# A change to a kernel

A Trainium2 kernel in raw Bass. Each change is traced through the code before it is run; then its result is given, and at the end why.

## The inputs

The reference program's inputs, by name, type and shape:

~~~text
L0_attn_x: float32 [2, 2048, 256]
L0_attn_norm_w: float32 [256]
L0_attn_in_proj_w: float32 [1024, 256]
L0_attn_conv_w: float32 [512, 4]
L0_attn_conv_b: float32 [512]
L0_attn_x_proj_w: float32 [48, 512]
L0_attn_dt_proj_w: float32 [512, 16]
L0_attn_dt_proj_b: float32 [512]
L0_attn_A_log: float32 [512, 16]
L0_attn_D: float32 [512]
L0_attn_out_proj_w: float32 [256, 512]
L0_ffn_w1_w: float32 [1024, 256]
L0_ffn_w1_s: float32 [1024]
L0_ffn_w2_w: float32 [1024, 256]
L0_ffn_w2_s: float32 [1024]
L0_ffn_h1_w: float32 [1024, 1024]
L0_ffn_h1_s: float32 [1024]
L0_ffn_h2_w: float32 [1024, 1024]
L0_ffn_h2_s: float32 [1024]
L0_ffn_w3_w: float32 [256, 1024]
L0_ffn_w3_s: float32 [256]
~~~

## The kernel

This version passes the check below. Parts that the changes do not touch are left out, as marked.

~~~python
from contextlib import ExitStack
import concourse.bass as bass
from concourse import mybir
ALU = mybir.AluOpType
ACT = mybir.ActivationFunctionType
AX = mybir.AxisListType
F32 = mybir.dt.float32
F32R = mybir.dt.float32r
I32 = mybir.dt.int32
P = 128
T = 256
TT = T // P
# ... lines 13 to 15 left out
class Steps:
    def __init__(self, sem, names):
        self.sem, self.names = sem, list(names)
        self.per_chunk = len(self.names)
    def at(self, chunk, name):
        return chunk * self.per_chunk + (2 * self.per_chunk + self.names.index(name) + 1)
    def piece(self, chunk, index):
        return chunk * (16 * self.per_chunk) + index * 16 + (2 * self.per_chunk + 1) * 16
def build(nc, x, in_proj, x_proj, dt_proj, out_proj, w1, w2, h1, h2, w3, cols, w3_s, out):
    B, L, DM = x.shape
    R, DI = dt_proj.shape
    N = (x_proj.shape[1] - R) // 2
    HID = w1.shape[1]
    CONV = 4
    DT, KM, HM = DI // P, DM // P, HID // P
# ... lines 31 to 33 left out
    at, col_at = 0, {}
# ... lines 35 to 42 left out
    with ctx:
# ... lines 44 to 47 left out
        def sem(name):
            return ctx.enter_context(nc.semaphore(name))
        w_in = sb("w_in", [P, KM, 2 * DI])
        AT_DT, AT_C = 2 * 32, 3 * 32
        XC = AT_C + N
# ... lines 53 to 62 left out
        A = sb("A", [P, DT * N])
        ident = sb("ident", [P, P])
        ones = sb("ones", [P, 1])
        xh = sb("xh", [P, TT, DM])
        u_ext = sb("u_ext", [P, DT, CONV - 1 + T])
        uc = [sb(f"uc{i}", [P, DT, T]) for i in range(2)]
        z = [sb(f"z{i}", [P, DT, T]) for i in range(2)]
        delta = [sb(f"delta{i}", [P, DT, T]) for i in range(2)]
        X = [sb(f"X{i}", [P, DT, T]) for i in range(2)]
        xdbl = sb("xdbl", [XC, T])
        CT = [sb(f"CT{i}", [P, TT, N]) for i in range(2)]
        e_sp = sb("e_sp", [P, DT, T])
        hn = e_sp[:, 0:2, :]
        hT = e_sp[:, 2:4, :]
        dtx = xdbl[AT_DT:AT_DT + R, :]
# ... lines 78 to 84 left out
        S = [sb(f"S{i}", [P, DT, T]) for i in range(3)]
        gate = sb("gate", [P, 1])
        carry = sb("carry", [P, N, DT])
        xt = sb("xt", [P, TT, DM])
        o = sb("o", [P, TT, DM])
        x1_both = sb("x1", [P, 2, TT, DM])
        x1 = [x1_both[:, i, :, :] for i in range(2)]
        xf_hi = sb("xf_hi", [P, KM, T], F32R)
# ... lines 93 to 96 left out
        mr = [sb(f"mr{i}", [P, 2, TT]) for i in range(2)]
        tstat = sb("tstat", [P, TT, 6])
        tmv = sb("tmv", [P, TT, 2])
        tsm = sb("tsm", [P, 10, TT])
        fstat = sb("fstat", [P, TT, 6])
        fmv = sb("fmv", [P, TT, 2])
        fsm = sb("fsm", [P, 5, TT])
# ... lines 104 to 111 left out
        END_PIECES = LAYER_PIECES + TT * HM
        dA = [pb(f"dA{i}", [P, 2, T]) for i in range(2)]
        sT = [pb(f"sT{i}", [P, DI]) for i in range(TT)]
        hP = [pb(f"hP{i}", [P, 2, T]) for i in range(2)]
        fP = [pb(f"fP{i}", [P, 2, T]) for i in range(2)]
        def c_(name, i, n=1):
            return col[:, col_at[name] + i:col_at[name] + i + n]
# ... lines 119 to 153 stand in the diff
        b_in = [Steps(sem(f"b_in{i}"), range(LOADS // 2)) for i in range(2)]
        out_stored = Steps(sem("out_stored"), ["dma"] * 15 + ["landed"])
        tail_piece_in = Steps(sem("tail_piece_in"), range(TAIL_PIECES))
        tail_piece_used = Steps(sem("tail_piece_used"), range(TAIL_PIECES))
        end_piece_in = Steps(sem("end_piece_in"), range(END_PIECES))
        end_piece_used = Steps(sem("end_piece_used"), range(END_PIECES))
# ... lines 160 to 191 left out
        HALVES = 2 * N
# ... lines 193 to 199 left out
        def slot_before(c, par, n):
# ... lines 201 to 203 left out
            for m in range(N - 1, -1, -1):
                if slot(1 - par, m) == slot(par, n):
                    return c - 1, m
        USES = (["yT0", "yT1", "h2_0", "h2_1", "out"] + [f"h2_{m}" for m in range(2, HM)] + ["xfT", "w3"] + [f"{branch}{i}" for i in range(HM // 2) for branch in "ab"] + [f"h1_{m}" for m in range(HM)])
        def ring(par, use):
            return fP[(par + USES.index(use)) % 2]
# ... lines 210 to 218 stand in the diff
                    return end_vec, c - 2, "out"
                if name.startswith("h2"):
                    return end_act, c - 2, name
                if name.startswith("h1"):
                    return tail_act, c - 1, name
                return (tail_act if name[0] == "a" else tail_vec), c - 1, f"{name[0]}{2 * int(name[1:]) + 1}"
# ... lines 225 to 234 left out
        def _(sp):
            start(sp, xh_in, xt_in, out_stored, tail_piece_in, end_piece_in)
# ... lines 237 to 241 left out
            xp = x_proj.rearrange("(k p) n -> p k n", p=P)
# ... lines 243 to 264 left out
            def body(c, par, scan=False, head=False, tail=False, end=False, prepare=False,
# ... lines 266 to 269 left out
                if end:
                    with sp.If(some_lo[0] != 0):
# ... lines 272 to 276 left out
                        for t in range(TT):
# ... lines 278 to 284 left out
                if tail:
# ... lines 286 to 290 left out
                                sp.dma_start(piece, tiles_of(w)[m * 2 + t, 0]).then_inc(tail_piece_in.sem, 16)
                        with sp.Fori(0, HM) as m:
                            for q in range(pairs):
                                sp.wait_ge(tail_piece_used.sem,
                                           tail_piece_used.at(c - 1, 2 * HM) - 1 + q + m * pairs)
                                sp.dma_start(piece, tiles_of(h1)[m, q]).then_inc(tail_piece_in.sem, 16)
# ... lines 297 to 309 stand in the diff
                        load_stage(s)
            iterate(sp, body)
            sp.wait_ge(out_stored.sem, out_stored.at(CHUNKS - 1, "landed"))
        @block.gpsimd
        def _(pool):
            start(pool, head_pool, scan_pool, tail_pool, end_pool)
            pool.memset(w_x[:, :, :], 0.0).then_inc(gaps_clear, 1)
            pool.memset(ones[:, :], 1.0).then_inc(ident_made, 1)
            pool.memset(ident[:, :], 0.0).then_inc(ident_made, 1)
            pool.wait_ge(ident_made, 2)
            pool.affine_select(out=ident[:, :], in_=ident[:, :], compare_op=ALU.not_equal, fill=1.0,
                               base=0, pattern=[[-1, P]], channel_multiplier=1).then_inc(ident_made, 1)
            def front(c, par, n):
# ... lines 323 to 325 left out
                if n == 0:
                    pool.wait_ge(head_pool.sem, head_pool.at(c, "X"))
                before, m = slot_before(c, par, n)
                pool.wait_ge(turn_pe.sem, turn_pe.at(before, f"t{TT - 1}_{m}"))
                pool.wait_ge(carry_act.sem, carry_act.at(before, f"h{m}"))
                row = Bs[:, n // PER_LOAD % 2, n % PER_LOAD, :]
                pool.tensor_tensor(S[slot(par, n)][:, :, :], X[par][:, :, :],
                                   row[:, None, :].broadcast_to([P, DT, T]),
                                   ALU.mult).then_inc(scan_pool.sem, 1)
            def head_step(h, hp, hs):
                if hs == 27:
                    pool.wait_ge(head_vec.sem, head_vec.at(h, "res"))
# ... lines 338 to 345 stand in the diff
                half = slice(0, HM // 2)
# ... lines 347 to 352 stand in the diff
                if hs == 0:
# ... lines 354 to 359 stand in the diff
                    n = hs // 2
                    if scan and hs % 2 == 1 and n + 2 < N:
                        front(c, par, n + 2)
                    if end:
                        end_step(c - 2, par, hs)
                    if tail:
                        tail_step(c - 1, 1 - par, hs)
                    if head:
                        head_step(c + 1, 1 - par, hs)
                    if head and hs >= HALVES - 2:
# ... lines 370 to 372 left out
        def _(pe):
            start(pe, head_pe, turn_pe, tail_pe, end_pe, tail_piece_used, end_piece_used)
# ... lines 375 to 377 left out
            def products(dst, lhs, rhs, k):
                for i in range(k):
                    mm = pe.matmul(dst, lhs(i), rhs(i), start=(i == 0), stop=(i == k - 1))
                return mm
            def split_products(dst, w, cols_, hi, lo, k, used, landed, chunk, piece):
                for i in range(k):
                    if piece is None:
                        pe.matmul(dst, w[:, i, cols_], hi[:, i, :], start=(i == 0), stop=False)
                        mm = pe.matmul(dst, w[:, i, cols_], lo[:, i, :], start=False, stop=(i == k - 1))
                    else:
                        if i % 2 == 0:
                            pe.wait_ge(landed.sem, landed.piece(chunk, piece + i // 2))
                        part = w_piece[:, (i % 2) * P:(i % 2 + 1) * P]
                        pe.matmul(dst, part, hi[:, i, :].bitcast(F32), start=(i == 0), stop=False)
                        mm = pe.matmul(dst, part, lo[:, i, :].bitcast(F32), start=False, stop=(i == k - 1))
                        if i % 2 == 1:
                            mm.then_inc(used.sem, 1)
                if piece is not None:
                    pe.wait_ge(used.sem, used.at(chunk, piece + k // 2 - 1))
                    mm = pe.nop()
                return mm
            def turn(c, par, n, t):
                if t == 0:
                    pe.wait_ge(scan_vec.sem, scan_vec.at(c, f"d23_{n}"))
                if n > 0:
                    pe.wait_ge(acc_vec.sem, acc_vec.at(c, f"y{t}_{n - 1}"))
                else:
                    pe.wait_ge(acc_vec.sem, acc_vec.at(c - 1, f"y{t}_{N - 1}"))
                for d in range(DT):
                    mm = pe.transpose(sT[t][:, d * P:(d + 1) * P], S[slot(par, n)][:, d, t * P:(t + 1) * P],
                                      ident[:, :])
                mm.then_inc(turn_pe.sem, 1)
# ... lines 410 to 416 stand in the diff
                                              ident[:, :])
                    mm.then_inc(head_pe.sem, 1)
                if 10 <= hs < 14:
# ... lines 420 to 449 stand in the diff
                    pe.wait_ge(tail_vec.sem, tail_vec.at(f, "xf_lo"))
                steps, chunk, reader = last_reader(f + 1, name)
                pe.wait_ge(steps.sem, steps.at(chunk, reader))
                for t in range(2):
                    m = 2 * i + t
                    mm = split_products(ring(1 - fp, name)[:, t, :], (w_1, w_2)[which], slice(m * P, (m + 1) * P),
                                        xfT_hi, xfT_lo, KM, tail_piece_used, tail_piece_in, f,
                                        4 * i + 2 * which + t if stream else None)
                mm.then_inc(tail_pe.sem, 1)
            def hidden1(f, fp, m, stream):
                if m == 0:
                    pe.wait_ge(tail_pool.sem, tail_pool.at(f, "lo0_0"))
                    pe.wait_ge(tail_vec.sem, tail_vec.at(f, "lo0_1"))
# ... lines 463 to 465 left out
                split_products(ring(1 - fp, f"h1_{m}")[:, 0, :], w_h1, slice(m * P, (m + 1) * P), Ghi, Glo, HM,
                               tail_piece_used, tail_piece_in, f, piece if stream else None).then_inc(tail_pe.sem, 1)
            def hidden2(g, gp, m, stream, tail):
                if m == 0:
                    pe.wait_ge(end_pool.sem, end_pool.at(g, "lo1_0"))
# ... lines 471 to 475 left out
            def last_product(g, gp, stream, tail):
                pe.wait_ge(end_pool.sem, end_pool.at(g, "lo2_0"))
# ... lines 478 to 480 left out
                for t in range(TT):
                    dst = ring(gp, "w3")[:, t, :]
                    tok = slice(t * P, (t + 1) * P)
                    for k in range(HM):
                        if not stream:
                            pe.matmul(dst, Ghi[:, k, tok], w_3[:, k, :], start=(k == 0), stop=False)
                            mm = pe.matmul(dst, Glo[:, k, tok], w_3[:, k, :], start=False, stop=(k == HM - 1))
# ... lines 488 to 492 left out
                if stream:
                    pe.wait_ge(end_piece_used.sem, end_piece_used.at(g, END_PIECES - 1))
                    mm = pe.nop()
                mm.then_inc(end_pe.sem, 1)
            def tail_step(f, fp, hs):
                if hs == 2:
                    for i in range(2):
                        steps, chunk, name = last_reader(f + 1, f"yT{i}")
                        pe.wait_ge(steps.sem, steps.at(chunk, name))
                        for t in range(TT):
                            pe.wait_ge(acc_vec.sem, acc_vec.at(f, f"y{t}_{N - 1}"))
                            for d in range(2):
                                mm = pe.transpose(ring(1 - fp, f"yT{i}")[:, d, t * P:(t + 1) * P],
# ... lines 506 to 512 stand in the diff
                        mm = products(ring(1 - fp, "out")[:, t, :], lambda k: z[fp][:, k, t * P:(t + 1) * P],
                                      lambda k: w_out[:, k, :], DT)
                    mm.then_inc(tail_pe.sem, 1)
                if hs == 13:
                    pe.wait_ge(tail_act.sem, tail_act.at(f, "xf"))
                    steps, chunk, name = last_reader(f + 1, "xfT")
                    pe.wait_ge(steps.sem, steps.at(chunk, name))
                    for k in range(KM):
                        for t in range(TT):
                            mm = pe.transpose(ring(1 - fp, "xfT")[:, k, t * P:(t + 1) * P],
                                              o[:, t, k * P:(k + 1) * P], ident[:, :])
                    mm.then_inc(tail_pe.sem, 1)
                if 15 <= hs < 19:
                    with pe.If(some_lo[0] != 0):
                        for which in range(2):
                            branch(f, fp, which, hs - 15, True)
                    with pe.Else():
                        for which in range(2):
                            branch(f, fp, which, hs - 15, False)
# ... lines 532 to 547 left out
            def body(c, par, scan=False, head=False, tail=False, end=False, prepare=False,
                     seq_start=None, head_seq_start=None, j=None):
                for hs in range(HALVES):
# ... lines 551 to 563 left out
                    for s in stages_at(c, hs - 1):
                        pe.wait_ge(stage_marked, s + 1)
                        for i in range(2):
                            mm = pe.matmul(counts, ones[:, :], staging[s % 3][:, i * 2 * T:(i + 1) * 2 * T],
                                           start=(s == 0 and i == 0), stop=(s == len(STAGES) - 1 and i == 1))
                        mm.then_inc(stage_counted, 1)
# ... lines 570 to 574 left out
        def _(act):
            start(act, head_act, decay_act, carry_act, tail_act, end_act, b_stored, b_in[0], b_in[1])
            for landed in b_in:
                act.sem_inc(landed.sem, 30 * (LOADS // 2))
            act.wait_ge(cols_in, 16)
            act.preload_act_table_set(LN_EXP)
            act.activation(A[:, :], c_("A_log", 0, DT * N), ACT.Exp).then_inc(A_made, 1)
            act.wait_ge(A_made, 1)
            act.mul(A[:, :], A[:, :], -1.0).then_inc(A_made, 1)
            act.wait_ge(A_made, 2)
            def round_stage(s):
                w, src, k = STAGES[s]
                n = SC // src.shape[1]
                act.wait_ge(stage_in[s % 3], 16 * (s // 3 + 1))
# ... lines 589 to 595 stand in the diff
                else:
                    act.wait_ge(scan_vec.sem, scan_vec.at(c - 1, f"{read}{N - 1}"))
                for i in range(2):
                    d = 2 * half + i
                    a = act.activation(dA[half][:, i, :], delta[par][:, d, :], ACT.Exp,
                                       scale=A[:, d * N + n:d * N + n + 1])
                a.then_inc(decay_act.sem, 1)
            def keep(c, par, n):
                act.wait_ge(scan_vec.sem, scan_vec.at(c, f"d23_{n}"))
                act.copy(carry[:, n, :], S[slot(par, n)][:, :, T - 1]).then_inc(carry_act.sem, 1)
            def store_B(h, hp):
                act.wait_ge(head_act.sem, head_act.at(h, "dtx"))
                for landed in b_in:
                    act.wait_ge(landed.sem, landed.piece(h - 2, LOADS // 2 - 1))
                act.dma_start(b_rows[hp, :].rearrange("(n t) -> n t", n=N), xdbl[0:N, :]).then_inc(b_stored.sem, 16)
            def load_B(h, hp, q):
                if q == 0:
                    act.wait_ge(b_stored.sem, b_stored.at(h, "landed"))
# ... lines 614 to 621 left out
            def normed(dst, src, sm, r):
                for t in range(TT):
                    a = act.activation(dst[:, t, :], src[:, t, :], ACT.Identity,
                                       scale=sm[:, r, t:t + 1], bias=sm[:, r + 1, t:t + 1])
                return a
            def head_step(h, hp, hs):
                if hs in (3, 5):
                    i, src, w = (1, 0, "w") if hs == 3 else (2, 6, "w2")
                    act.wait_ge(head_vec.sem, head_vec.at(h, w))
                    act.activation(hsm[:, src + 1, :], hsm[:, src, :], ACT.Ln).then_inc(head_act.sem, 1)
                    act.wait_ge(head_act.sem, head_act.at(h, f"ln{i}"))
                    act.activation(hsm[:, src + 2, :], hsm[:, src + 1, :], ACT.Exp,
                                   scale=-0.5).then_inc(head_act.sem, 1)
                if hs == 7:
                    act.wait_ge(head_vec.sem, head_vec.at(h, "nmr12"))
                    act.wait_ge(head_pool.sem, head_pool.at(h - 1, "log1p"))
                    normed(hn, xh, hsm, 12).then_inc(head_act.sem, 1)
                if hs == 9:
                    act.wait_ge(head_pe.sem, head_pe.at(h, "hT"))
                    for k in range(KM):
                        a = act.activation(hT[:, k, :], hP[0][:, k, :], ACT.Copy, scale=c_("norm_w", k))
                    a.then_inc(head_act.sem, 1)
# ... lines 644 to 657 stand in the diff
                    act.wait_ge(head_pe.sem, head_pe.at(h, "xp"))
                    act.wait_ge(head_pe.sem, head_pe.at(h - 1, "cT"))
                    act.wait_ge(b_stored.sem, b_stored.at(h - 1, "landed"))
# ... lines 661 to 703 stand in the diff
                    act.activation(tsm[:, src + 1, :], tsm[:, src, :], ACT.Ln).then_inc(tail_act.sem, 1)
                    act.wait_ge(tail_act.sem, tail_act.at(f, f"{s}_ln"))
                    act.activation(tsm[:, src + 2, :], tsm[:, src + 1, :], ACT.Exp,
                                   scale=-0.5).then_inc(tail_act.sem, 1)
                if hs == 8:
                    act.wait_ge(tail_vec.sem, tail_vec.at(f, "o_nmr"))
                    normed(o, o, tsm, 3).then_inc(tail_act.sem, 1)
                if hs == 12:
                    act.wait_ge(tail_vec.sem, tail_vec.at(f, "x_nmr"))
                    normed(o, x1[fp], tsm, 8).then_inc(tail_act.sem, 1)
                if hs == 14:
                    act.wait_ge(tail_pe.sem, tail_pe.at(f, "xfT"))
                    act.copy(xfT_hi, ring(1 - fp, "xfT")[:, :, :]).then_inc(tail_act.sem, 1)
                if 15 <= hs < 19:
                    if hs == 15:
                        act.wait_ge(end_pool.sem, end_pool.at(f - 1, "lo2_0"))
                        act.wait_ge(end_vec.sem, end_vec.at(f - 1, "lo2_1"))
                    i = hs - 15
                    act.wait_ge(tail_pe.sem, tail_pe.at(f, f"a{i}"))
                    for t in range(2):
                        m = 2 * i + t
                        act.activation(Rw[:, m, :], ring(1 - fp, f"a{i}")[:, t, :], ACT.Copy,
                                       scale=c_("w1_s", m)).then_inc(tail_act.sem, 1)
# ... lines 727 to 730 left out
                if 24 <= hs < 32:
                    m = hs - 24
                    if m == 0:
                        act.wait_ge(tail_pool.sem, tail_pool.at(f, "lo0_0"))
                        act.wait_ge(tail_vec.sem, tail_vec.at(f, "lo0_1"))
                    act.wait_ge(tail_pe.sem, tail_pe.at(f, f"h1_{m}"))
                    act.activation(Rw[:, m, :], ring(1 - fp, f"h1_{m}")[:, 0, :], ACT.Copy,
                                   scale=c_("h1_s", m)).then_inc(tail_act.sem, 1)
# ... lines 739 to 749 left out
            def end_step(g, gp, hs):
                if 4 <= hs < 12:
                    m = hs - 4
                    if m == 0:
                        act.wait_ge(end_pool.sem, end_pool.at(g, "lo1_0"))
                        act.wait_ge(end_vec.sem, end_vec.at(g, "lo1_1"))
                    act.wait_ge(end_pe.sem, end_pe.at(g, f"h2_{m}"))
                    act.activation(Rw[:, m, :], ring(gp, f"h2_{m}")[:, 0, :], ACT.Copy,
                                   scale=c_("h2_s", m)).then_inc(end_act.sem, 1)
# ... lines 759 to 766 left out
                    act.wait_ge(end_vec.sem, end_vec.at(g, "nmr"))
# ... lines 768 to 794 left out
        def _(dve):
# ... lines 796 to 841 left out
                    dve.wait_ge(head_act.sem, head_act.at(c, "ct"))
# ... lines 843 to 848 left out
            def head_step(h, hp, hs, first):
                if hs == 3:
                    dve.wait_ge(xh_in.sem, xh_in.at(h, "landed"))
                    stats(head_vec, h, ("x_stats", "x_aggr"), xh, hstat, hmv, hsm[:, 0, :])
                if hs == 4:
                    r1 = hsm[:, 3, :]
                    dve.wait_ge(head_act.sem, head_act.at(h, "ex1"))
                    newton(head_vec, h, ("n1", "n2", "r1"), hsm, 0, r1)
                    dve.tensor_tensor(hsm[:, 5, :], r1, r1, ALU.mult).then_inc(head_vec.sem, 1)
                    dve.wait_ge(head_vec.sem, head_vec.at(h, "q1"))
                    dve.tensor_tensor(hsm[:, 5, :], hsm[:, 5, :], hmv[:, :, 1], ALU.mult).then_inc(head_vec.sem, 1)
                    dve.wait_ge(head_vec.sem, head_vec.at(h, "q2"))
                    dve.tensor_scalar(hsm[:, 6, :], hsm[:, 5, :], RMS_EPS, None, ALU.add).then_inc(head_vec.sem, 1)
                    minus_mean(hsm[:, 4, :], hmv, r1).then_inc(head_vec.sem, 1)
                if hs == 6:
                    dve.wait_ge(head_act.sem, head_act.at(h, "ex2"))
                    newton(head_vec, h, ("m1", "m2", "r2"), hsm, 6, hsm[:, 9, :])
                    dve.tensor_tensor(hsm[:, 12, :], hsm[:, 3, :], hsm[:, 9, :], ALU.mult).then_inc(head_vec.sem, 1)
                    dve.tensor_copy(mr[hp][:, :, :], hsm[:, 3:5, :])
                    dve.wait_ge(head_vec.sem, head_vec.at(h, "r12"))
                    minus_mean(hsm[:, 13, :], hmv, hsm[:, 12, :]).then_inc(head_vec.sem, 1)
                if hs == 10:
                    ahead, last = u_ext[:, :, 0:CONV - 1], u_ext[:, :, T:T + CONV - 1]
                    if isinstance(first, bool):
                        if first:
                            dve.memset(ahead, 0.0).then_inc(head_vec.sem, 1)
                        else:
                            dve.tensor_copy(ahead, last).then_inc(head_vec.sem, 1)
                    else:
                        with dve.If(first):
# ... lines 879 to 905 stand in the diff
                dve.tensor_copy(Ghi[:, high, :], Rw[:, high, :]).then_inc(steps.sem, 1)
                dve.wait_ge(steps.sem, steps.at(c, hi))
                dve.tensor_tensor(Glo[:, high, :], Rw[:, high, :], Ghi[:, high, :].bitcast(F32),
                                  ALU.subtract).then_inc(steps.sem, 1)
            def split_input(f, fp):
                dve.wait_ge(tail_act.sem, tail_act.at(f, "xf_hi"))
                dve.wait_ge(end_pe.sem, end_pe.at(f - 1, "w3"))
                dve.tensor_tensor(xfT_lo, ring(1 - fp, "xfT")[:, :, :], xfT_hi.bitcast(F32),
                                  ALU.subtract).then_inc(tail_vec.sem, 1)
            def tail_step(f, fp, hs, head):
                if hs == 2:
# ... lines 917 to 939 stand in the diff
                    dve.wait_ge(tail_act.sem, tail_act.at(f, "o_ex"))
# ... lines 941 to 950 stand in the diff
                    newton(tail_vec, f, ("x_n1", "x_n2", "x_r"), tsm, 5, tsm[:, 8, :])
                    minus_mean(tsm[:, 9, :], tmv, tsm[:, 8, :]).then_inc(tail_vec.sem, 1)
# ... lines 953 to 959 stand in the diff
                        dve.tensor_scalar((X[fp], e_sp)[m // DT][:, m % DT, :], ring(1 - fp, f"b{i}")[:, t, :],
                                          c_("w2_s", m), None, ALU.mult).then_inc(tail_vec.sem, 1)
                if hs == 20:
                    dve.wait_ge(tail_act.sem, tail_act.at(f, "silu0"))
                    dve.wait_ge(tail_vec.sem, tail_vec.at(f, f"b{HM - 1}"))
                    dve.tensor_tensor(Rw[:, low, :], Rw[:, low, :], X[fp][:, :, :], ALU.mult).then_inc(tail_vec.sem, 1)
                    dve.wait_ge(tail_act.sem, tail_act.at(f, "silu1"))
                    dve.tensor_tensor(Rw[:, high, :], Rw[:, high, :], e_sp[:, :, :], ALU.mult).then_inc(tail_vec.sem, 1)
                    dve.wait_ge(end_pe.sem, end_pe.at(f - 1, "w3"))
                    split_high(tail_vec, f, "gated1", tail_vec, "hi0_1")
            def end_step(g, gp, hs):
                if hs == 1:
                    split_high(tail_act, g, "gelu1_1", end_vec, "hi1_1")
                if hs == 13:
                    split_high(end_act, g, "gelu2_1", end_vec, "hi2_1")
                if hs == 15:
                    dve.wait_ge(end_pe.sem, end_pe.at(g, "w3"))
                    dve.tensor_tensor(o[:, :, :], ring(gp, "w3")[:, :, :],
                                      s_3[:, None, :].broadcast_to([P, TT, DM]), ALU.mult).then_inc(end_vec.sem, 1)
                    dve.wait_ge(end_vec.sem, end_vec.at(g, "out"))
                    stats(end_vec, g, ("stats", "aggr"), o, fstat, fmv, fsm[:, 0, :])
                if hs == 17:
# ... lines 982 to 990 stand in the diff
                    with dve.If(seq_start):
                        dve.wait_ge(carry_act.sem, carry_act.at(c - 1, f"h{N - 1}"))
                        dve.memset(carry[:, :, :], 0.0).then_inc(carry_clear, 1)
                    with dve.Else():
                        dve.memset(gate[:, :], 0.0).then_inc(carry_clear, 1)
                    dve.wait_ge(carry_clear, j + 2)
                for hs in range(HALVES):
# ... lines 998 to 1000 left out
                    if hs % 2 == 0:
                        if scan and n >= 2:
                            gather(c, par, n - 2, 1)
                        if tail and n == 0:
                            gather(c - 1, 1 - par, N - 2, 1)
                    else:
                        if scan and n >= 1:
                            gather(c, par, n - 1, 0)
                        if tail and n == 0:
                            gather(c - 1, 1 - par, N - 1, 0)
# ... lines 1011 to 1030 left out
def kernel(**inputs):
# ... lines 1032 to 1037 left out
    A, F = "L0_attn_", "L0_ffn_"
# ... lines 1039 to 1059 left out
~~~

## The check

Each version is built for the chip and then run in the instruction-level simulator with its race detector on. The run must end, and the outputs must be finite and agree with the reference within bounds. A version can fail by a data race, a semaphore race, a deadlock, NaN or inf, wrong values, a read of memory that it has not written, or a refusal by the build. The simulator fills memory that was never written with NaN and refuses most reads of bytes that still belong to an earlier tile.

## Change 1, to the kernel above

~~~diff
--- before.py
+++ after.py
@@ -119,35 +119,35 @@
         head_vec = Steps(sem("head_vec"),
                          ["x_stats", "x_aggr", "w", "n1", "n2", "r1", "q1", "q2", "w2", "nmr1",
                           "m1", "m2", "r2", "r12", "nmr12", "halo", "tap0", "tap1", "tap2",
-                          "t1", "res", "delta"])
+                          "t1", "res"])
         scan_vec = Steps(sem("scan_vec"),
                          [f"{k}{n}" for n in range(N) for k in ("d01_", "d23_")])
         acc_vec = Steps(sem("acc_vec"), [f"y{t}_{n}" for n in range(N) for t in range(TT)])
         tail_vec = Steps(sem("tail_vec"),
-                         ["y_d0", "y_d1", "yz", "o_mul", "o_add", "o_stats", "o_aggr", "o_w", "o_n1", "o_n2",
-                          "o_r", "o_nmr", "x1", "x_stats", "x_aggr", "x_w", "x_n1", "x_n2", "x_r",
+                         ["y_d0", "y_d1", "yz0", "yz1", "o_add", "o_stats", "o_aggr", "o_w", "o_n1", "o_n2",
+                          "o_r", "o_nmr", "x_stats", "x_aggr", "x_w", "x_n1", "x_n2", "x_r",
                           "x_nmr", "xf_lo"] + [f"b{m}" for m in range(HM)] + ["gated0", "gated1", "hi0_1", "lo0_1"])
         end_vec = Steps(sem("end_vec"),
                         ["hi1_1", "lo1_1", "hi2_1", "lo2_1", "out", "stats", "aggr", "w", "n1", "n2", "r",
-                         "nmr", "sum"])
+                         "nmr"])
         head_act = Steps(sem("head_act"),
-                         ["ln1", "ex1", "ln2", "ex2", "hn", "hT", "u0", "u1", "cbase", "silu", "z0", "z1",
-                          "dtx", "v0", "v1", "e", "ct", "l"])
+                         ["ln1", "ex1", "ln2", "ex2", "hn", "hT", "z0", "z1", "u0", "u1", "cbase", "silu0", "silu1",
+                          "zs", "dtx", "ct", "v0", "v1", "e", "l"])
         decay_act = Steps(sem("decay_act"), [f"{k}{n}" for n in range(N) for k in ("e01_", "e23_")])
         carry_act = Steps(sem("carry_act"), [f"h{n}" for n in range(N)])
         tail_act = Steps(sem("tail_act"),
-                         ["o_ln", "o_ex", "o_norm", "x_ln", "x_ex", "xf", "xf_hi"] + [f"a{m}" for m in range(HM)]
+                         ["o_base", "o_ln", "o_ex", "o_norm", "x_ln", "x_ex", "xf", "xf_hi"] + [f"a{m}" for m in range(HM)]
                          + ["silu0", "silu1", "hi0_0"] + [f"h1_{m}" for m in range(HM)] + ["gelu1_0", "hi1_0", "gelu1_1"])
         end_act = Steps(sem("end_act"), [f"h2_{m}" for m in range(HM)] + ["gelu2_0", "hi2_0", "gelu2_1", "ln", "ex", "norm"])
-        head_pe = Steps(sem("head_pe"), ["hT", "u0", "u1", "z0", "z1", "xp", "d0", "d1", "cT"])
+        head_pe = Steps(sem("head_pe"), ["hT", "z0", "z1", "u0", "u1", "xp", "cT", "d0", "d1"])
         turn_pe = Steps(sem("turn_pe"), [f"t{t}_{n}" for n in range(N) for t in range(TT)])
         tail_pe = Steps(sem("tail_pe"),
                         ["yT0", "yT1", "out", "xfT"] + [f"{branch}{i}" for i in range(HM // 2) for branch in "ab"] + [f"h1_{m}" for m in range(HM)])
         end_pe = Steps(sem("end_pe"), [f"h2_{m}" for m in range(HM)] + ["w3"])
-        head_pool = Steps(sem("head_pool"), ["log1p", "X"])
+        head_pool = Steps(sem("head_pool"), ["log1p", "delta", "X"])
         scan_pool = Steps(sem("scan_pool"), [f"dBu{n}" for n in range(N)])
-        tail_pool = Steps(sem("tail_pool"), ["lo0_0"])
-        end_pool = Steps(sem("end_pool"), ["lo1_0", "lo2_0"])
+        tail_pool = Steps(sem("tail_pool"), ["x1", "lo0_0"])
+        end_pool = Steps(sem("end_pool"), ["lo1_0", "lo2_0", "sum"])
         xh_in = Steps(sem("xh_in"), ["dma"] * 15 + ["landed"])
         xt_in = Steps(sem("xt_in"), ["dma"] * 15 + ["landed"])
         b_stored = Steps(sem("b_stored"), ["dma"] * 15 + ["landed"])
@@ -210,9 +210,9 @@
         def last_reader(c, use, tail=True, end=True):
             def reader(c, name):
                 if name[:2] == "yT":
-                    return tail_vec, c - 1, f"y_d{name[2]}"
+                    return tail_vec, c - 1, f"yz{name[2]}"
                 if name == "out":
-                    return tail_vec, c - 1, "o_mul"
+                    return tail_vec, c - 1, "o_add"
                 if name == "xfT":
                     return tail_vec, c - 1, "xf_lo"
                 if name == "w3":
@@ -297,13 +297,13 @@
                     with sp.Else():
                         sp.nop()
                 if end:
-                    sp.wait_ge(end_vec.sem, end_vec.at(c - 2, "sum"))
+                    sp.wait_ge(end_pool.sem, end_pool.at(c - 2, "sum"))
                     sp.dma_start(x_out[c - 2], x1[par][:, :, :]).then_inc(out_stored.sem, 16)
                 if head and not (isinstance(c, int) and c + 2 >= CHUNKS):
                     sp.wait_ge(head_act.sem, head_act.at(c + 1, "hn"))
                     sp.dma_start(xh[:, :, :], x_in[c + 2]).then_inc(xh_in.sem, 16)
                 if scan:
-                    sp.wait_ge(tail_vec.sem, tail_vec.at(c - 1, "x1"))
+                    sp.wait_ge(tail_pool.sem, tail_pool.at(c - 1, "x1"))
                     sp.dma_start(xt[:, :, :], x_in[c]).then_inc(xt_in.sem, 16)
                 if prepare:
                     for s in range(3, len(STAGES)):
@@ -338,8 +338,12 @@
                     pool.wait_ge(head_act.sem, head_act.at(h, "l"))
                     pool.tensor_tensor(X[hp][:, :, :], X[hp][:, :, :], e_sp[:, :, :],
                                        ALU.add).then_inc(head_pool.sem, 1)
+                    pool.wait_ge(head_act.sem, head_act.at(h, "v1"))
+                    pool.wait_ge(head_pool.sem, head_pool.at(h, "log1p"))
+                    pool.tensor_tensor(delta[hp][:, :, :], delta[hp][:, :, :], X[hp][:, :, :],
+                                       ALU.add).then_inc(head_pool.sem, 1)
                 if hs == 29:
-                    pool.wait_ge(head_vec.sem, head_vec.at(h, "delta"))
+                    pool.wait_ge(head_pool.sem, head_pool.at(h, "delta"))
                     pool.tensor_tensor(X[hp][:, :, :], delta[hp][:, :, :], uc[hp][:, :, :],
                                        ALU.mult).then_inc(head_pool.sem, 1)
             def low_half(act_steps, c, name):
@@ -347,6 +351,10 @@
                 pool.wait_ge(act_steps.sem, act_steps.at(c, name))
                 return pool.tensor_tensor(Glo[:, half, :], Rw[:, half, :], Ghi[:, half, :].bitcast(F32), ALU.subtract)
             def tail_step(f, fp, hs):
+                if hs == 8:
+                    pool.wait_ge(tail_act.sem, tail_act.at(f, "o_norm"))
+                    pool.wait_ge(out_stored.sem, out_stored.at(f - 2, "landed"))
+                    pool.tensor_tensor(x1[fp][:, :, :], xt[:, :, :], o[:, :, :], ALU.add).then_inc(tail_pool.sem, 1)
                 if hs == 21:
                     low_half(tail_act, f, "hi0_0").then_inc(tail_pool.sem, 1)
             def end_step(g, gp, hs):
@@ -354,6 +362,9 @@
                     low_half(tail_act, g, "hi1_0").then_inc(end_pool.sem, 1)
                 if hs == 12:
                     low_half(end_act, g, "hi2_0").then_inc(end_pool.sem, 1)
+                if hs == 19:
+                    pool.wait_ge(end_act.sem, end_act.at(g, "norm"))
+                    pool.tensor_tensor(x1[gp][:, :, :], x1[gp][:, :, :], o[:, :, :], ALU.add).then_inc(end_pool.sem, 1)
             def body(c, par, scan=False, head=False, tail=False, end=False, prepare=False,
                      seq_start=None, head_seq_start=None, j=None):
                 for hs in range(HALVES):
@@ -410,7 +421,8 @@
             def head_step(h, hp, hs):
                 if hs == 8:
                     pe.wait_ge(head_act.sem, head_act.at(h, "hn"))
-                    pe.wait_ge(head_act.sem, head_act.at(h - 1, "ct"))
+                    pe.wait_ge(head_act.sem, head_act.at(h - 1, "l"))
+                    pe.wait_ge(head_vec.sem, head_vec.at(h - 1, "res"))
                     for k in range(KM):
                         for t in range(TT):
                             mm = pe.transpose(hP[0][:, k, t * P:(t + 1) * P], hn[:, t, k * P:(k + 1) * P],
@@ -420,30 +432,30 @@
                     q = hs - 10
                     if q == 0:
                         pe.wait_ge(head_act.sem, head_act.at(h, "hT"))
-                        pe.wait_ge(head_act.sem, head_act.at(h - 1, "v1"))
-                    else:
-                        pe.wait_ge(head_act.sem, head_act.at(h, ("hT", "u0", "u1")[q - 1]))
+                    elif q >= 2:
+                        pe.wait_ge(head_act.sem, head_act.at(h, ("z0", "z1")[q - 2]))
                     for d in range(2):
-                        m = 2 * q + d
+                        m = (2 * q + d + DT) % (2 * DT)
                         mm = products(hP[(q + 1) % 2][:, d, :], lambda k: w_in[:, k, m * P:(m + 1) * P],
                                       lambda k: hT[:, k, :], KM)
                     mm.then_inc(head_pe.sem, 1)
                 if hs == 20:
-                    pe.wait_ge(head_act.sem, head_act.at(h, "z0"))
+                    pe.wait_ge(head_act.sem, head_act.at(h, "silu1"))
                     products(hP[1][0:XC, 0, :], lambda k: w_x[:, k, :], lambda k: uc[hp][:, k, :],
                              DT).then_inc(head_pe.sem, 1)
                 if hs == 22:
                     pe.wait_ge(head_act.sem, head_act.at(h, "dtx"))
+                    for t in range(TT):
+                        mm = pe.transpose(hP[1][:, 1, t * XC:(t + 1) * XC], xdbl[:, t * P:(t + 1) * P],
+                                          ident[0:XC, 0:XC])
+                    mm.then_inc(head_pe.sem, 1)
                     for q in range(2):
+                        if q == 1:
+                            pe.wait_ge(head_act.sem, head_act.at(h, "ct"))
                         for d in range(2):
                             m = 2 * q + d
                             mm = pe.matmul(hP[q][:, d, :], w_dt[:, m * P:(m + 1) * P], dtx, start=True, stop=True)
                         mm.then_inc(head_pe.sem, 1)
-                if hs == 25:
-                    pe.wait_ge(head_act.sem, head_act.at(h, "v0"))
-                    for t in range(TT):
-                        mm = pe.transpose(hP[0][:, t, 0:XC], xdbl[:, t * P:(t + 1) * P], ident[0:XC, 0:XC])
-                    mm.then_inc(head_pe.sem, 1)
             def branch(f, fp, which, i, stream):
                 name = f"{'ab'[which]}{i}"
                 if name == "a0":
@@ -506,7 +518,7 @@
                                                   acc[:, t, (2 * i + d) * P:(2 * i + d + 1) * P], ident[:, :])
                         mm.then_inc(tail_pe.sem, 1)
                 if hs == 4:
-                    pe.wait_ge(tail_vec.sem, tail_vec.at(f, "yz"))
+                    pe.wait_ge(tail_vec.sem, tail_vec.at(f, "yz1"))
                     steps, chunk, name = last_reader(f + 1, "out")
                     pe.wait_ge(steps.sem, steps.at(chunk, name))
                     for t in range(TT):
@@ -589,7 +601,7 @@
                 act.copy(w[:, k:k + n, :], staging[s % 3].rearrange("p (k n) -> p k n", k=n)).then_inc(stage_hi, 1)
             def front(c, par, n, half):
                 if half == 0 and n == 0:
-                    act.wait_ge(head_vec.sem, head_vec.at(c, "delta"))
+                    act.wait_ge(head_pool.sem, head_pool.at(c, "delta"))
                 read = ("d01_", "d23_")[half]
                 if n >= 1:
                     act.wait_ge(scan_vec.sem, scan_vec.at(c, f"{read}{n - 1}"))
@@ -644,14 +656,20 @@
                 if hs in (11, 12):
                     q = hs - 11
                     if q == 0:
+                        act.wait_ge(tail_pe.sem, tail_pe.at(h - 2, "out"))
+                    act.wait_ge(head_pe.sem, head_pe.at(h, f"z{q}"))
+                    act.copy(z[hp][:, 2 * q:2 * q + 2, :], hP[(q + 1) % 2][:, :, :]).then_inc(head_act.sem, 1)
+                if hs in (13, 14):
+                    q = hs - 13
+                    if q == 0:
                         act.wait_ge(head_vec.sem, head_vec.at(h, "halo"))
                     act.wait_ge(head_pe.sem, head_pe.at(h, f"u{q}"))
                     act.copy(u_ext[:, 2 * q:2 * q + 2, CONV - 1:], hP[(q + 1) % 2][:, :, :]).then_inc(head_act.sem, 1)
-                if hs == 13:
+                if hs == 14:
                     act.wait_ge(head_act.sem, head_act.at(h, "u1"))
-                    act.wait_ge(tail_pe.sem, tail_pe.at(h - 2, "out"))
                     for d in range(DT):
-                        a = act.activation(uc[hp][:, d, :], u_ext[:, d, CONV - 1:], ACT.Identity,
+                        u = hP[(d // 2 + 1) % 2][:, d % 2, :]
+                        a = act.activation(u, u, ACT.Identity,
                                            scale=c_("conv_w", d * CONV + CONV - 1), bias=c_("conv_b", d))
                     a.then_inc(head_act.sem, 1)
                 if hs == 21:
@@ -661,43 +679,51 @@
                     act.copy(xdbl[:, :], hP[1][0:XC, 0, :]).then_inc(head_act.sem, 1)
                 if hs == 22:
                     store_B(h, hp)
+                if hs == 22:
+                    act.wait_ge(head_pe.sem, head_pe.at(h, "cT"))
+                    act.wait_ge(acc_vec.sem, acc_vec.at(h - 2, f"y{TT - 1}_{N - 1}"))
+                    act.copy(CT[hp][:, :, :], hP[1][:, 1, 0:TT * XC].rearrange("p (t n) -> p t n", t=TT)[:, :, AT_C:XC])\
+                       .then_inc(head_act.sem, 1)
                 if hs in (23, 24):
                     q = hs - 23
-                    if q == 0:
-                        act.wait_ge(tail_vec.sem, tail_vec.at(h - 2, "gated1"))
                     act.wait_ge(head_pe.sem, head_pe.at(h, f"d{q}"))
                     for i in range(2):
                         d = 2 * q + i
-                        act.activation(e_sp[:, d, :], hP[q][:, i, :], ACT.Abs, bias=c_("dt_b", d))
-                        a = act.activation(delta[hp][:, d, :], hP[q][:, i, :], ACT.Relu, bias=c_("dt_b", d))
+                        act.activation(delta[hp][:, d, :], hP[q][:, i, :], ACT.Relu, bias=c_("dt_b", d))
+                        a = act.activation(hP[q][:, i, :], hP[q][:, i, :], ACT.Abs, bias=c_("dt_b", d))
                     a.then_inc(head_act.sem, 1)
                 if hs == 24:
                     act.wait_ge(head_act.sem, head_act.at(h, "v1"))
-                    act.activation(e_sp[:, :, :], e_sp[:, :, :], ACT.Exp, scale=-1.0).then_inc(head_act.sem, 1)
+                    for q in range(2):
+                        a = act.activation(hP[q][:, :, :], hP[q][:, :, :], ACT.Exp, scale=-1.0)
+                    a.then_inc(head_act.sem, 1)
                 if hs in (24, 28):
                     load_B(h, hp, (hs - 24) // 4)
-                if hs == 26:
-                    act.wait_ge(head_pe.sem, head_pe.at(h, "cT"))
-                    act.wait_ge(acc_vec.sem, acc_vec.at(h - 2, f"y{TT - 1}_{N - 1}"))
-                    act.copy(CT[hp][:, :, :], hP[0][:, :, AT_C:XC]).then_inc(head_act.sem, 1)
-                    act.wait_ge(head_vec.sem, head_vec.at(h, "res"))
-                    act.activation(e_sp[:, :, :], e_sp[:, :, :], ACT.Ln, bias=1.0).then_inc(head_act.sem, 1)
+                if hs == 25:
+                    act.wait_ge(head_act.sem, head_act.at(h, "e"))
+                    act.wait_ge(tail_vec.sem, tail_vec.at(h - 2, "gated1"))
+                    for q in range(2):
+                        a = act.activation(e_sp[:, 2 * q:2 * q + 2, :], hP[q][:, :, :], ACT.Ln, bias=1.0)
+                    a.then_inc(head_act.sem, 1)
             def silus(h, hp, f, fp, head, tail):
                 if head:
                     act.wait_ge(head_vec.sem, head_vec.at(h, "tap2"))
-                    act.activation(uc[hp][:, :, :], uc[hp][:, :, :], ACT.Silu).then_inc(head_act.sem, 1)
-                    act.wait_ge(head_pe.sem, head_pe.at(h, "z0"))
-                    act.activation(z[hp][:, 0:2, :], hP[1][:, :, :], ACT.Silu).then_inc(head_act.sem, 1)
+                    for q in range(2):
+                        act.activation(uc[hp][:, 2 * q:2 * q + 2, :], hP[(q + 1) % 2][:, :, :],
+                                       ACT.Silu).then_inc(head_act.sem, 1)
+                    act.wait_ge(head_act.sem, head_act.at(h, "z1"))
+                    act.activation(z[hp][:, :, :], z[hp][:, :, :], ACT.Silu).then_inc(head_act.sem, 1)
                 if tail:
                     act.wait_ge(tail_act.sem, tail_act.at(f, f"a{HM - 1}"))
                     for i in range(2):
                         half = slice(i * HM // 2, (i + 1) * HM // 2)
                         act.activation(Rw[:, half, :], Rw[:, half, :], ACT.Silu).then_inc(tail_act.sem, 1)
-                if head:
-                    act.wait_ge(head_pe.sem, head_pe.at(h, "z1"))
-                    act.activation(z[hp][:, 2:4, :], hP[0][:, :, :], ACT.Silu).then_inc(head_act.sem, 1)
                 act.preload_act_table_set(LN_EXP)
             def tail_step(f, fp, hs):
+                if hs == 3:
+                    act.wait_ge(xt_in.sem, xt_in.at(f, "landed"))
+                    act.wait_ge(end_pool.sem, end_pool.at(f - 2, "sum"))
+                    normed(o, xt, mr[fp], 0).then_inc(tail_act.sem, 1)
                 if hs in (7, 10):
                     s, src = ("o", 0) if hs == 7 else ("x", 5)
                     act.wait_ge(tail_vec.sem, tail_vec.at(f, f"{s}_w"))
@@ -879,27 +905,27 @@
                             dve.memset(ahead, 0.0).then_inc(head_vec.sem, 1)
                         with dve.Else():
                             dve.tensor_copy(ahead, last).then_inc(head_vec.sem, 1)
-                if hs in (14, 15, 16):
-                    k = hs - 14
+                if hs in (15, 16, 17):
+                    k = hs - 15
                     if k == 0:
                         dve.wait_ge(head_act.sem, head_act.at(h, "cbase"))
                     else:
                         dve.wait_ge(head_vec.sem, head_vec.at(h, f"tap{k - 1}"))
                     for d in range(DT):
-                        a = dve.scalar_tensor_tensor(uc[hp][:, d, :], u_ext[:, d, k:k + T],
-                                                     c_("conv_w", d * CONV + k), uc[hp][:, d, :], ALU.mult, ALU.add)
+                        u = hP[(d // 2 + 1) % 2][:, d % 2, :]
+                        a = dve.scalar_tensor_tensor(u, u_ext[:, d, k:k + T], c_("conv_w", d * CONV + k), u,
+                                                     ALU.mult, ALU.add)
                     a.then_inc(head_vec.sem, 1)
                 if hs == 25:
                     dve.wait_ge(head_act.sem, head_act.at(h, "e"))
-                    dve.tensor_scalar(X[hp][:, :, :], e_sp[:, :, :], 1.0, -1.0,
-                                      ALU.add, ALU.add).then_inc(head_vec.sem, 1)
+                    for q in range(2):
+                        a = dve.tensor_scalar(X[hp][:, 2 * q:2 * q + 2, :], hP[q][:, :, :], 1.0, -1.0, ALU.add, ALU.add)
+                    a.then_inc(head_vec.sem, 1)
                     dve.wait_ge(head_vec.sem, head_vec.at(h, "t1"))
-                    dve.tensor_tensor(X[hp][:, :, :], e_sp[:, :, :], X[hp][:, :, :],
-                                      ALU.subtract).then_inc(head_vec.sem, 1)
-                if hs == 28:
-                    dve.wait_ge(head_pool.sem, head_pool.at(h, "log1p"))
-                    dve.tensor_tensor(delta[hp][:, :, :], delta[hp][:, :, :], X[hp][:, :, :],
-                                      ALU.add).then_inc(head_vec.sem, 1)
+                    for q in range(2):
+                        a = dve.tensor_tensor(X[hp][:, 2 * q:2 * q + 2, :], hP[q][:, :, :],
+                                              X[hp][:, 2 * q:2 * q + 2, :], ALU.subtract)
+                    a.then_inc(head_vec.sem, 1)
             low, high = slice(0, HM // 2), slice(HM // 2, HM)
             def split_high(before, c, name, steps, hi):
                 dve.wait_ge(before.sem, before.at(c, name))
@@ -917,23 +943,18 @@
                     for i in range(2):
                         dve.wait_ge(tail_pe.sem, tail_pe.at(f, f"yT{i}"))
                         for d in (2 * i, 2 * i + 1):
-                            a = dve.scalar_tensor_tensor(uc[fp][:, d, :], uc[fp][:, d, :], c_("D", d),
-                                                         ring(1 - fp, f"yT{i}")[:, d % 2, :], ALU.mult, ALU.add)
+                            y = ring(1 - fp, f"yT{i}")[:, d % 2, :]
+                            a = dve.scalar_tensor_tensor(y, uc[fp][:, d, :], c_("D", d), y, ALU.mult, ALU.add)
                         a.then_inc(tail_vec.sem, 1)
-                    dve.wait_ge(tail_vec.sem, tail_vec.at(f, "y_d1"))
-                    dve.tensor_tensor(z[fp][:, :, :], uc[fp][:, :, :], z[fp][:, :, :],
-                                      ALU.mult).then_inc(tail_vec.sem, 1)
+                    for i in range(2):
+                        dve.wait_ge(tail_vec.sem, tail_vec.at(f, f"y_d{i}"))
+                        dve.tensor_tensor(z[fp][:, 2 * i:2 * i + 2, :], ring(1 - fp, f"yT{i}")[:, :, :],
+                                          z[fp][:, 2 * i:2 * i + 2, :], ALU.mult).then_inc(tail_vec.sem, 1)
                 if hs == 6:
-                    dve.wait_ge(xt_in.sem, xt_in.at(f, "landed"))
+                    dve.wait_ge(tail_act.sem, tail_act.at(f, "o_base"))
                     dve.wait_ge(tail_pe.sem, tail_pe.at(f, "out"))
-                    for t in range(TT):
-                        a = dve.scalar_tensor_tensor(o[:, t, :], xt[:, t, :], mr[fp][:, 0, t:t + 1],
-                                                     ring(1 - fp, "out")[:, t, :], ALU.mult, ALU.add)
-                    a.then_inc(tail_vec.sem, 1)
-                    dve.wait_ge(tail_vec.sem, tail_vec.at(f, "o_mul"))
-                    for t in range(TT):
-                        a = dve.tensor_scalar(o[:, t, :], o[:, t, :], mr[fp][:, 1, t:t + 1], None, ALU.add)
-                    a.then_inc(tail_vec.sem, 1)
+                    dve.tensor_tensor(o[:, :, :], ring(1 - fp, "out")[:, :, :], o[:, :, :],
+                                      ALU.add).then_inc(tail_vec.sem, 1)
                     dve.wait_ge(tail_vec.sem, tail_vec.at(f, "o_add"))
                     stats(tail_vec, f, ("o_stats", "o_aggr"), o, tstat, tmv, tsm[:, 0, :])
                 if hs == 7:
@@ -941,10 +962,7 @@
                     newton(tail_vec, f, ("o_n1", "o_n2", "o_r"), tsm, 0, tsm[:, 3, :])
                     minus_mean(tsm[:, 4, :], tmv, tsm[:, 3, :]).then_inc(tail_vec.sem, 1)
                 if hs == 9:
-                    dve.wait_ge(tail_act.sem, tail_act.at(f, "o_norm"))
-                    dve.wait_ge(out_stored.sem, out_stored.at(f - 2, "landed"))
-                    dve.tensor_tensor(x1[fp][:, :, :], xt[:, :, :], o[:, :, :], ALU.add).then_inc(tail_vec.sem, 1)
-                    dve.wait_ge(tail_vec.sem, tail_vec.at(f, "x1"))
+                    dve.wait_ge(tail_pool.sem, tail_pool.at(f, "x1"))
                     stats(tail_vec, f, ("x_stats", "x_aggr"), x1[fp], tstat, tmv, tsm[:, 5, :])
                 if hs == 11:
                     dve.wait_ge(tail_act.sem, tail_act.at(f, "x_ex"))
@@ -953,7 +971,7 @@
                 if 16 <= hs < 20:
                     i = hs - 16
                     if 2 * i == HM // 2 and head:
-                        dve.wait_ge(head_pe.sem, head_pe.at(f + 2, "z1"))
+                        dve.wait_ge(head_pe.sem, head_pe.at(f + 2, "u1"))
                     dve.wait_ge(tail_pe.sem, tail_pe.at(f, f"b{i}"))
                     for t in range(2):
                         m = 2 * i + t
@@ -982,9 +1000,6 @@
                     dve.wait_ge(end_act.sem, end_act.at(g, "ex"))
                     newton(end_vec, g, ("n1", "n2", "r"), fsm, 0, fsm[:, 3, :])
                     minus_mean(fsm[:, 4, :], fmv, fsm[:, 3, :]).then_inc(end_vec.sem, 1)
-                if hs == 19:
-                    dve.wait_ge(end_act.sem, end_act.at(g, "norm"))
-                    dve.tensor_tensor(x1[gp][:, :, :], x1[gp][:, :, :], o[:, :, :], ALU.add).then_inc(end_vec.sem, 1)
             def body(c, par, scan=False, head=False, tail=False, end=False, prepare=False,
                      seq_start=None, head_seq_start=None, j=None):
                 if seq_start is not None:
~~~

### Trace

1. Hunks in order.
 - Step lists: `delta` moves to `head_pool`, `x1` to `tail_pool`, `sum` to `end_pool`; `yz0/yz1`, `silu0/silu1`, `zs` and `o_base` are added; `head_act` and `head_pe` are reordered.
 - `last_reader`: names `yz0/yz1` and `o_add`.
 - SP: waits for the moved `sum` and `x1`.
 - Pool: gains the adds for `delta`, `x1` and `sum`.
 - PE: z products before u; `cT` into `hP[1][:, 1]`; `hs == 8` waits for `l` and `res`.
 - ACT: copies z; `cbase`, Abs and Exp work in place in `hP`; `ct` at 22, Ln at 25; `o_base` at tail 3.
 - DVE: taps in `hP`; `t1` and `res` read `hP`; `y_d` in place in the ring; `o_add` is one add.

2. Does each increment order match its list?
 - ACT runs ln1, ex1, ln2, ex2, hn, hT, z0 (11), z1 (12), u0 (13), u1 and cbase (14), silu0, silu1, zs, dtx (21), ct (22), v0 (23), v1 and e (24), l (25): the list exactly.
 - PE runs hT, z0, z1, u0, u1, xp, cT, d0, d1: the same.
 - Pool head: log1p, delta, X. Pool tail: x1 (8), lo0_0 (21). Pool end: lo1_0, lo2_0, sum (19).
 - DVE tail: y_d0, y_d1, yz0, yz1, o_add. The counts agree.

3. The u/z swap, with DT = 4. `m = (2 * q + d + DT) % (2 * DT)` gives 4,5 / 6,7 / 0,1 / 2,3 for q = 0..3, in banks hP[1], hP[0], hP[1], hP[0]. Is a bank reused early? q=1 takes hP[0] after `hT`, already awaited at q=0; q=2 waits `z0`, q=3 waits `z1`. The first write of the chunk waits `l` and `res` of h-1. All four reuses are covered.

4. `cbase`: for d=0,1 `u` is in hP[1], for d=2,3 in hP[0], matching u0 and u1. ACT waits for `u1`, so both copies out are complete. DVE taps wait `cbase` and then the preceding tap. Each has one PSUM input, and the fp32 output into PSUM is legal. The silus wait `tap2`; `xp` waits `silu1`, after which neither bank has a pending reader.

5. Could z or uc be overwritten early? z[hp] and uc[hp] still belong to h-2 until its product. `act.wait_ge(tail_pe.sem, tail_pe.at(h - 2, "out"))` now stands at hs 11, before the first z copy, and `out` itself waits `yz1`. The later uc write follows on ACT. Closed.

6. `cT`: XC = 96 + 16 = 112, and 2·112 = 224 columns fit the 256 of `hP[1][:, 1, :]`. `xp` in row 0 has been read, since `dtx` is awaited. `d0` goes to hP[0] while ACT reads hP[1]; `d1` waits `ct`. Can PE waiting on `ct` form a cycle? ACT needs `cT`, incremented before that wait, and an h-2 accumulator step gathered at hs 1. The visible lines give no cycle; the PE body's scan lines are left out.

7. `v0`, `v1`, `e`: Relu reads hP[q], then Abs overwrites it. No other engine is there. Exp waits `v1`, covering both banks.

8. After `e`, who touches hP? DVE at 25:
 `dve.wait_ge(head_act.sem, head_act.at(h, "e"))`, then `t1` reads hP[0] and hP[1], and `res` reads both again.
 ACT at 25: `act.wait_ge(head_act.sem, head_act.at(h, "e"))` and `gated1` of h-2, then Ln reads hP[0] and hP[1].
 Does anything order ACT's reads against DVE's? The former Ln waited `head_vec.at(h, "res")`; that wait was removed. `gated1` comes from hs 20, before `t1`. DVE waits for no `l`.
 PE waits for `l` and `res` separately in the next head, and Pool joins them at 27, both after the reads.
 So each 2 KiB bank is open to both engines from the same `e` on.

9. Is read against read harmless? The bytes do not change. The Trainium skill's PSUM page says, however, that two engines on one bank and quadrant at once raise `PSUM_COLLISION`, with ScalarE-read against VectorE-read included and wrong data returned. Both instructions span all four quadrants. In the first head, with h = 0, `gated1` of chunk -2 is met by the starting count, so nothing there separates them either. This is an unordered bank conflict.

10. DVE tail: `y_d0` overwrites yT0 in its ring bank, `yz0` waits for it, and z is the other, SBUF, input. The new `last_reader` entries name the final readers `yz0`, `yz1` and `o_add`. PE's `out` is released by `yz1`.

11. `o_base`: it waits for xt and for `end_pool.at(f - 2, "sum")`, the last Pool read of `o`. Could `mr[fp]` be replaced, since head h = f+2 shares its parity? DVE writes it at hs 6 after `ex2`, which ACT completes at hs 5, behind `o_base` at 3. Closed by FIFO order.

12. Pool moves: `x1` waits `o_norm` and `out_stored` of f-2; stats and the xt reload wait `tail_pool` x1. `sum` waits `norm`, and SP's store waits `sum`. `delta` waits `v1` and `log1p`, X waits `delta`, decay waits `delta`. All operands are SBUF.

13. e_sp: hn waits `log1p` of h-1. hT's last reader is now `u1`, and DVE's branch write waits `head_pe.at(f + 2, "u1")`. Ln's write waits `gated1`. No gap remains here.

14. Weighing: orders, counts, shapes and buffers hold. The one fault is the concurrent hP reads by ACT Ln and DVE `t1`/`res`, which nothing orders from the first head on. It should be met as a PSUM bank conflict. The doubt is whether the detector counts two reads, since the values themselves would be right if it does not.

Verdict before the run: it fails with a data race (chance of passing: 42 in 100).

### Result

The version failed with a data race.

~~~text
PsumBankConflict: PSUM bank conflict (core 0): Activation READ(hP0) and the earlier DVE READ(hP0) both use PSUM bank 4, partitions 0-31, and nothing orders them: the earlier instruction is DVE instruction #36 and engine Activation is only synchronized with DVE instructions through #34.
Prior Instruction I-13354 : DVE TensorScalarPtr wait:S[head_act]>=59 out=[dt.float32@X0_set:[[1024, 128], [1, 512]]] in=[dt.float32@hP0_set:[[512, 128], [1, 512]], 1, -1] op0=AluOpType.add reverse0=False op1=AluOpType.add reverse1=False apply_transpose=False is_tensor_scalar_addr=False is_scalar_tensor_tensor=False is_tensor_tensor_scan=False negate_second_output=False 
Current Instruction I-10951 : ACT Activation wait:S[tail_vec]>=30 out=[dt.float32@e_sp_set:[[1024, 128], [1, 512]]] in=[dt.float32@hP0_set:[[512, 128], [1, 512]], 1, 1, 0] func=ActivationFunctionType.Ln 
~~~

## Trying a fix

Step 8 found it: ACT's Ln on `hP0` in bank 4 knows DVE only through #34, while #36, a `t1` read, is unordered. Ln must wait for `res`, which covers both halves; hs 26 is the position where that wait stood before the change. No other printed pair shows the slip.

~~~diff
--- before.py
+++ after.py
@@ -700,6 +700,7 @@
                 if hs in (24, 28):
                     load_B(h, hp, (hs - 24) // 4)
-                if hs == 25:
+                if hs == 26:
                     act.wait_ge(head_act.sem, head_act.at(h, "e"))
+                    act.wait_ge(head_vec.sem, head_vec.at(h, "res"))
                     act.wait_ge(tail_vec.sem, tail_vec.at(h - 2, "gated1"))
                     for q in range(2):
~~~

`res` is the last DVE read of either bank, so both `t1` and `res` end before Ln starts, and the next PE write still waits for `l`. The step lists and counts stay as they are. ACT at hs 26 waits for DVE at hs 25, as the passing kernel did, and Pool needs `l` only at 27, so a deadlock is unlikely. A second fault hidden behind this first stop is the main remaining risk. Chance of passing: 80 in 100.

The patched version passed the check.

The run confirms that Ln behind `res` satisfies the check, though the patched version was not run on a chip. The patch cures the fault. It gives up the overlap of Ln with DVE's `t1` and `res` reads, and Ln's new place at hs 25. The kept wait for `e` is redundant, since DVE's reads already wait for it. Adding the `res` wait at hs 25 would order the pair too, but was not tried.

## Why change 1 failed

The deciding rule is on the Trainium skill's PSUM page: two engines on one bank and quadrant must be ordered, reads against reads included. If the two overlap, a chip raises `PSUM_COLLISION`, and readers mostly get wrong data. Before the change, Ln waited for `head_vec.at(h, "res")` and its operands were in SBUF; both protections went.

The trace in hindsight. Step 8 decided it, and it holds. Step 9 named the first head and the starting count, which the message's counts 59 and 30 bear out.

The result settles the doubt of step 14: the detector does count two reads. Step 2 leans on the call site of `silus`, and step 6 on left-out PE scan lines and on N = 16, which is not printed. The trace named no second fault; the patched version leaves the other hunks' accesses as they were, and no run tested those hunks alone.

To carry over. When a temporary moves from SBUF to PSUM, list every access that any engine makes to each bank, and check that the waits, direct or through other steps, order any two by different engines in the same bank and quadrant, reads against reads included; a removed wait that looked needless for the data may have been the only one.
